# A change to a kernel

A Trainium2 kernel in Tile for eight cores. Each change is traced through the code before it is run; then its result is given, and at the end why.

## The inputs

From the reference program:

~~~python
kernel_name = 'mk_flamingo_gated_d1_seqx_r4_959515'
~~~

The reference program's inputs, by name, type and shape, before any split over the cores:

~~~text
x: bfloat16 [4, 512, 512]
ctx_1024: bfloat16 [4, 512, 256]
g_xattn: bfloat16 [1]
g_ffn: bfloat16 [1]
L0_xattn_Wq: bfloat16 [128, 256]
L0_xattn_bq: bfloat16 [128]
L0_xattn_Wk: bfloat16 [128, 256]
L0_xattn_bk: bfloat16 [128]
L0_ffn_router_w: bfloat16 [8, 512]
L0_ffn_shared_gate: bfloat16 [352, 512]
L0_ffn_shared_up: bfloat16 [352, 512]
L0_ffn_shared_down: bfloat16 [512, 352]
L0_ffn_w_gate: bfloat16 [8, 352, 512]
L0_ffn_w_up: bfloat16 [8, 352, 512]
L0_ffn_w_down: bfloat16 [8, 512, 352]
~~~

## The kernel

This version passes the check below.

~~~python
import numpy as np
import ml_dtypes
from concourse import mybir
from concourse.replica_groups import get_cc_xor_peer_info
BF = mybir.dt.bfloat16
F32 = mybir.dt.float32
ALU = mybir.AluOpType
ACTF = mybir.ActivationFunctionType
AX = mybir.AxisListType
ENG = mybir.EngineType
C = 64
E = 8
PAIR = ("core_a", "core_b")
WIN = (0, 128, 224)
def input_shard_spec():
    return {
        "x": (PAIR, "hbm", None),
        "ctx_1024": (PAIR, None, None),
    }
def kernel(tc, ins, outs):
    nc = tc.nc
    out = outs[0]
    consts_np = np.zeros((128, 512), np.float32)
    consts_np[:, 0:128] = np.eye(128)
    consts_np[:, 128:256] = np.triu(np.ones((128, 128)))
    consts_np[:, 256:384] = 1.0
    consts_np[:, 384:512] = 1.0 + np.arange(128)[None, :]
    table = nc.inline_tensor(consts_np.astype(ml_dtypes.bfloat16))
    with (
        tc.sbuf_pool(name="sb", bufs=1) as sb,
        tc.sbuf_pool(name="wk", bufs=4) as wk,
        tc.psum_pool(name="psa", bufs=2) as psa,
        tc.psum_pool(name="ps", bufs=6) as ps,
    ):
        def T(shape, dt, name):
            return sb.tile(shape, dt, name=name)
        def bank(dt=F32):
            return ps.tile([128, 512 if dt == F32 else 1024], dt, tag="B", name="bank")
        def abank():
            return psa.tile([128, 512], F32, tag="A", name="abank")
        cst = T([128, 512], BF, "cst")
        ident, tri, ones, iota = (cst[:, i * 128:(i + 1) * 128] for i in range(4))
        ctxT = T([128, 2, 512], BF, "ctxT")
        wqk = T([128, 2, 256], BF, "wqk")
        xT = T([128, 4, 256], BF, "xT")
        x = T([128, 2, 512], BF, "x")
        rw = T([8, 512], BF, "rw")
        bq = T([128, 1], BF, "bq")
        gg = T([128, 2], BF, "gg")
        sgT = T([128, 4, 352], BF, "sgT")
        suT = T([128, 4, 352], BF, "suT")
        sdT = T([128, 3, 512], BF, "sdT")
        wgT = T([128, 4, E * 352], BF, "wgT")
        wuT = T([128, 4, E * 352], BF, "wuT")
        wdT = T([128, 3, E * 512], BF, "wdT")
        xin = ins["x"][0]
        nc.sync.dma_start_transpose(out=ctxT[:], in_=ins["ctx_1024"][0])
        nc.scalar.dma_start(out=wqk[:, 0, :], in_=ins["L0_xattn_Wq"][:, :])
        nc.scalar.dma_start(out=wqk[:, 1, :], in_=ins["L0_xattn_Wk"][:, :])
        warm = T([128, 1], F32, "warm")
        nc.vector.memset(warm[:], 0.0)
        nc.scalar.activation(warm[:], warm[:], ACTF.Exp)
        nc.gpsimd.dma_start(out=bq[:], in_=ins["L0_xattn_bq"][:].rearrange("(p o) -> p o", o=1))
        nc.gpsimd.dma_start(out=cst[:], in_=table[:, :])
        nc.gpsimd.dma_start(out=gg[:, 0:1], in_=ins["g_xattn"][:].partition_broadcast(128))
        nc.gpsimd.dma_start(out=gg[:, 1:2], in_=ins["g_ffn"][:].partition_broadcast(128))
        nc.sync.dma_start(out=x[:], in_=xin.rearrange("(t p) n -> p t n", p=128))
        nc.sync.dma_start(out=rw[:], in_=ins["L0_ffn_router_w"][:, :])
        nc.sync.dma_start_transpose(out=xT[:], in_=xin)
        nc.sync.dma_start_transpose(out=sgT[:], in_=ins["L0_ffn_shared_gate"][:, :])
        nc.sync.dma_start_transpose(out=suT[:], in_=ins["L0_ffn_shared_up"][:, :])
        sdown = ins["L0_ffn_shared_down"]
        nc.sync.dma_start_transpose(out=sdT[:, 0:2, :], in_=sdown[:, 0:256])
        nc.sync.dma_start_transpose(out=sdT[:, 2:3, :], in_=sdown[:, 224:352])
        gate = ins["L0_ffn_w_gate"].rearrange("e i h -> (e i) h")
        up = ins["L0_ffn_w_up"].rearrange("e i h -> (e i) h")
        down = ins["L0_ffn_w_down"].rearrange("e h i -> (e h) i")
        def load_gu(a, b):
            nc.sync.dma_start_transpose(out=wgT[:, :, a * 352:b * 352], in_=gate[a * 352:b * 352, :])
            nc.sync.dma_start_transpose(out=wuT[:, :, a * 352:b * 352], in_=up[a * 352:b * 352, :])
        def load_d(a, b):
            nc.sync.dma_start_transpose(out=wdT[:, 0:2, a * 512:b * 512], in_=down[a * 512:b * 512, 0:256])
            nc.sync.dma_start_transpose(out=wdT[:, 2:3, a * 512:b * 512], in_=down[a * 512:b * 512, 224:352])
        load_gu(0, 2)
        load_d(0, 2)
        load_gu(2, 4)
        load_d(2, 4)
        load_gu(4, 8)
        load_d(4, 8)
        half = T([128, 2], F32, "half")
        nc.gpsimd.memset(half[:], -0.5)
        pA = bank()
        for ci in range(2):
            nc.tensor.matmul(pA[:, ci * 256:(ci + 1) * 256], wqk[:, 0, ci * 128:(ci + 1) * 128], wqk[:, 1, :],
                             start=True, stop=True)
        A = T([128, 2, 256], BF, "A")
        nc.vector.tensor_copy(A[:], pA[:].rearrange("p (i c) -> p i c", i=2))
        pu_ = bank()
        for cj in range(2):
            nc.tensor.matmul(pu_[:, cj:cj + 1], wqk[:, 1, cj * 128:(cj + 1) * 128], bq[:], start=True, stop=True)
        ub = T([128, 2], F32, "ub")
        nc.vector.tensor_copy(ub[:], pu_[:, 0:2])
        Bq = T([128, 2, 512], BF, "Bq")
        for cj in range(2):
            p = bank()
            for ci in range(2):
                nc.tensor.matmul(p[:], A[:, ci, cj * 128:(cj + 1) * 128], ctxT[:, ci, :], start=ci == 0, stop=ci == 1)
            if cj == 0:
                nc.scalar.activation(Bq[:, 0, :], p[:], ACTF.Identity, bias=ub[:, 0:1])
            else:
                nc.vector.tensor_scalar(Bq[:, 1, :], p[:], ub[:, 1:2], None, ALU.add)
        pT = T([128, 4, 512], BF, "pT")
        pn = T([128, 4, 512], BF, "pn")
        ens = []
        for m in range(4):
            en = bank()
            for cj in range(2):
                nc.tensor.matmul(en[:], Bq[:, cj, m * 128:(m + 1) * 128], ctxT[:, cj, :], start=cj == 0, stop=cj == 1)
            ens.append(en)
        for m in range(4):
            nm = wk.tile([128, 1], F32, name="nm")
            nc.vector.tensor_reduce(nm[:], ens[m][:], AX.X, ALU.max, negate=True)
            pe = wk.tile([128, 512], BF, name="pe")
            sm = wk.tile([128, 1], F32, name="sm")
            nc.scalar.activation(pe[:], ens[m][:], ACTF.Exp, bias=nm[:], accum_out=sm[:])
            rc = wk.tile([128, 1], F32, name="rc")
            nc.vector.reciprocal(rc[:], sm[:])
            nc.vector.tensor_scalar(pn[:, m, :], pe[:], rc[:], None, ALU.mult)
            pt = bank(BF)
            for n in range(4):
                nc.tensor.transpose(pt[:, n * 128:(n + 1) * 128], pn[:, m, n * 128:(n + 1) * 128], ident)
            src = pt[:, 0:512].rearrange("p (n m) -> p n m", n=4)
            if m % 2 == 0:
                nc.scalar.copy(pT[:, :, m * 128:(m + 1) * 128], src)
            else:
                nc.vector.tensor_copy(pT[:, :, m * 128:(m + 1) * 128], src)
        tg = T([128, 2], F32, "tg")
        nc.scalar.activation(tg[:], gg[:], ACTF.Tanh)
        htg = T([128, 1], F32, "htg")
        nc.vector.tensor_scalar(htg[:], tg[:, 1:2], 0.5, None, ALU.mult)
        mv = T([128, 2, 2], F32, "mv")
        for t in range(2):
            st = wk.tile([128, 6], F32, name="st")
            nc.vector.bn_stats(st[:], x[:, t, :])
            nc.vector.bn_aggr(mv[:, t, :], st[:])
        ve = T([128, 2], F32, "ve")
        nc.vector.tensor_scalar(ve[:], mv[:, :, 1], 1e-5, None, ALU.add)
        rs = T([128, 2], F32, "rs")
        nc.gpsimd.tensor_tensor(rs[:], ve[:], half[:], ALU.pow)
        sa = T([128, 2], F32, "sa")
        nc.vector.tensor_scalar(sa[:], rs[:], tg[:, 0:1], None, ALU.mult)
        sb_ = T([128, 2], F32, "sb_")
        nc.vector.scalar_tensor_tensor(sb_[:], mv[:, :, 0], -1.0, sa[:], ALU.mult, ALU.mult)
        xb = T([128, 2, 512], F32, "xb")
        for t in range(2):
            nc.gpsimd.tensor_scalar(xb[:, t, :], x[:, t, :], sb_[:, t:t + 1], None, ALU.add)
        RG = T([128, 4, 18], BF, "RG")
        nc.gpsimd.memset(RG[:, :, 8:9], 1.0)
        prw = bank(BF)
        for k in range(4):
            nc.tensor.transpose(prw[:, k * E:(k + 1) * E], rw[0:E, k * 128:(k + 1) * 128], ident[0:E, 0:E])
        nc.vector.tensor_copy(RG[:, :, 0:E], prw[:, 0:4 * E].rearrange("p (k e) -> p k e", k=4))
        pws = bank()
        for k in range(4):
            nc.tensor.matmul(pws[:, 0:E], ones, RG[:, k, 0:E], start=k == 0, stop=k == 3)
        nws = T([128, E], F32, "nws")
        nc.vector.tensor_scalar(nws[:], pws[:, 0:E], -1.0 / 512, None, ALU.mult)
        pG = bank()
        for n in range(4):
            for m in range(4):
                nc.tensor.matmul(pG[:, n * 9:(n + 1) * 9], pn[:, m, n * 128:(n + 1) * 128], RG[:, m, 0:9],
                                 start=m == 0, stop=m == 3)
        nc.vector.tensor_copy(RG[:, :, 9:18], pG[:, 0:36].rearrange("p (n e) -> p n e", n=4))
        plg = bank()
        for l in range(2):
            for n in range(4):
                nc.tensor.matmul(plg[:, l * 18:(l + 1) * 18], xT[:, n, l * 128:(l + 1) * 128], RG[:, n, :],
                                 start=n == 0, stop=n == 3)
        lr = T([128, 36], F32, "lr")
        nc.vector.tensor_copy(lr[:], plg[:, 0:36])
        lt = T([128, 2, 9], F32, "lt")
        lg = T([128, 2, E], F32, "lg")
        mx = T([128, 2, E], F32, "mx")
        for l in range(2):
            nc.vector.scalar_tensor_tensor(lt[:, l, :], lr[:, l * 18 + 9:l * 18 + 18], sa[:, l:l + 1],
                                           lr[:, l * 18:l * 18 + 9], ALU.mult, ALU.add)
            nc.vector.scalar_tensor_tensor(lg[:, l, :], nws[:], lt[:, l, 8:9], lt[:, l, 0:8], ALU.mult, ALU.add)
            nc.vector.max(mx[:, l, :], lg[:, l, :])
        mask = T([128, 2, E], BF, "mask")
        nc.vector.tensor_tensor(mask[:], lg[:], mx[:, :, 1:2].broadcast_to((128, 2, E)), ALU.is_ge)
        mk = mask[:].rearrange("p t e -> p (t e)")
        pps = bank()
        nc.tensor.matmul(pps[:, 0:2 * E], tri, mk, start=True, stop=True)
        slot = T([128, 2, E], BF, "slot")
        nc.vector.tensor_tensor(slot[:].rearrange("p t e -> p (t e)"), pps[:, 0:2 * E], mk, ALU.mult)
        S = T([128, 2, E, C], BF, "S")
        xm = [abank() for _ in range(2)]
        for l in range(2):
            for m in range(4):
                ms = slice(m * 128, (m + 1) * 128)
                for n in range(4):
                    nc.tensor.matmul(xm[l][:, ms], xT[:, n, l * 128:(l + 1) * 128], pT[:, n, ms],
                                     start=n == 0, stop=n == 3)
        x1 = T([128, 2, 512], BF, "x1")
        s1 = T([128, 2], F32, "s1")
        s2 = T([128, 2], F32, "s2")
        for l in range(2):
            nc.vector.scalar_tensor_tensor(x1[:, l, :], xm[l][:], sa[:, l:l + 1], xb[:, l, :], ALU.mult, ALU.add,
                                           accum_out=s1[:, l:l + 1])
            sq = wk.tile([128, 512], BF, name="sq")
            nc.scalar.activation(sq[:], x1[:, l, :], ACTF.Square, accum_out=s2[:, l:l + 1])
        mean = T([128, 2], F32, "mean")
        nc.vector.tensor_scalar(mean[:], s1[:], 1.0 / 512, None, ALU.mult)
        m2 = T([128, 2], F32, "m2")
        nc.vector.tensor_tensor(m2[:], mean[:], mean[:], ALU.mult)
        nc.vector.tensor_scalar(m2[:], m2[:], -1e-5, None, ALU.add)
        var = T([128, 2], F32, "var")
        nc.vector.scalar_tensor_tensor(var[:], s2[:], 1.0 / 512, m2[:], ALU.mult, ALU.subtract)
        r2 = T([128, 2], F32, "r2")
        nc.gpsimd.tensor_tensor(r2[:], var[:], half[:], ALU.pow)
        xn = T([128, 2, 512], BF, "xn")
        for l in range(2):
            nc.vector.tensor_scalar(xn[:, l, :], x1[:, l, :], mean[:, l:l + 1], r2[:, l:l + 1],
                                    ALU.subtract, ALU.mult)
        xnT = T([128, 4, 256], BF, "xnT")
        for l in range(2):
            pt = bank(BF)
            for k in range(4):
                nc.tensor.transpose(pt[:, k * 128:(k + 1) * 128], xn[:, l, k * 128:(k + 1) * 128], ident)
            src = pt[:, 0:512].rearrange("p (n m) -> p n m", n=4)
            if l == 0:
                nc.scalar.copy(xnT[:, :, l * 128:(l + 1) * 128], src)
            else:
                nc.vector.tensor_copy(xnT[:, :, l * 128:(l + 1) * 128], src)
        for t in range(2):
            nc.vector.tensor_tensor(S[:, t], iota[:, 0:C].unsqueeze(1).broadcast_to((128, E, C)),
                                    slot[:, t, :].unsqueeze(2).broadcast_to((128, E, C)), ALU.is_equal)
        ex = T([128, 2, E], F32, "ex")
        nbm = T([128, 2], F32, "nbm")
        es = T([128, 2], F32, "es")
        nc.vector.scalar_tensor_tensor(nbm[:], mx[:, :, 0], -1.0, r2[:], ALU.mult, ALU.mult)
        for l in range(2):
            nc.scalar.activation(ex[:, l, :], lg[:, l, :], ACTF.Exp, bias=nbm[:, l:l + 1], scale=r2[:, l:l + 1],
                                 accum_out=es[:, l:l + 1])
        nc.vector.reciprocal(es[:], es[:])
        comb = T([128, 2, E], BF, "comb")
        nc.vector.tensor_tensor(comb[:], ex[:], es[:].unsqueeze(2).broadcast_to((128, 2, E)), ALU.mult)
        SW = T([128, 2, E, C], BF, "SW")
        for t in range(2):
            nc.gpsimd.tensor_tensor(SW[:, t], S[:, t], comb[:, t, :].unsqueeze(2).broadcast_to((128, E, C)), ALU.mult)
        c1 = T([128, 2], F32, "c1")
        nc.gpsimd.tensor_scalar(c1[:], r2[:], tg[:, 1:2], None, ALU.mult)
        c2 = T([128, 2], F32, "c2")
        nc.gpsimd.tensor_tensor(c2[:], mean[:], c1[:], ALU.mult)
        nc.gpsimd.tensor_scalar(c1[:], c1[:], 1.0, None, ALU.add)
        base = T([128, 2, 512], F32, "base")
        for l in range(2):
            nc.gpsimd.tensor_scalar(base[:, l, :], x1[:, l, :], c1[:, l:l + 1], c2[:, l:l + 1],
                                    ALU.mult, ALU.subtract)
        nc.gpsimd.memset(sdT[0:32, 2, :], 0.0)
        for a, b in ((0, 2), (2, 4), (4, 8)):
            nc.gpsimd.memset(wdT[0:32, 2, a * 512:b * 512], 0.0)
        acc = [abank() for _ in range(2)]
        xg = T([128, 4, E, 2, C], BF, "xg")
        ST = T([128, 2, 4, 128], BF, "ST")
        heS = T([128, 3, 256], BF, "heS")
        hes, des = {}, {}
        def gate_up(e, ts):
            n = C * len(ts)
            pg = bank()
            pu = bank() if len(ts) == 2 else pg
            uo = 0 if len(ts) == 2 else 3 * n
            for p, o, wt in ((pg, 0, wgT), (pu, uo, wuT)):
                for w in range(3):
                    for k in range(4):
                        nc.tensor.matmul(p[:, o + w * n:o + (w + 1) * n],
                                         wt[:, k, e * 352 + WIN[w]:e * 352 + WIN[w] + 128],
                                         xg[:, k, e, ts[0]:ts[-1] + 1, :].rearrange("p t c -> p (t c)"),
                                         start=k == 0, stop=k == 3)
            th = wk.tile([128, 3, len(ts), C], BF, name=f"the{len(ts)}")
            he = wk.tile([128, 3, len(ts), C], BF, name=f"he{len(ts)}", bufs=6)
            nc.scalar.activation(th[:].rearrange("p w t c -> p (w t c)"), pg[:, 0:3 * n], ACTF.Tanh, scale=0.5)
            nc.vector.scalar_tensor_tensor(he[:].rearrange("p w t c -> p (w t c)"),
                                           th[:].rearrange("p w t c -> p (w t c)"), 1.0,
                                           pu[:, uo:uo + 3 * n], ALU.add, ALU.mult)
            for i, t in enumerate(ts):
                hes[e, t] = he[:, :, i, :]
        def down_proj(q, t):
            p = bank()
            for w in range(3):
                for i in range(2):
                    e = 2 * q + i
                    nc.tensor.matmul(p[i * C:(i + 1) * C, :], hes[e, t][:, w, :], wdT[:, w, e * 512:(e + 1) * 512],
                                     start=w == 0, stop=w == 2)
            de = wk.tile([128, 512], BF, name="de")
            if t:
                nc.vector.tensor_copy(de[:], p[:])
            else:
                nc.scalar.copy(de[:], p[:])
            des[q, t] = de
        def combine(q, t):
            nc.tensor.matmul(acc[t][:], ST[:, t, q, :], des[q, t][:], start=False, stop=q == 3, skip_group_check=True)
        part = [T([128, 512], BF, f"part{t}") for t in range(2)]
        def finish(t, lo, hi):
            nc.vector.scalar_tensor_tensor(part[t][:, lo:hi], acc[t][:, lo:hi], htg[:], base[:, t, lo:hi],
                                           ALU.mult, ALU.add)
        with tc.manual_schedule(engines={ENG.PE}):
            for w in range(3):
                p = bank()
                for gi, wt in ((0, sgT), (1, suT)):
                    for k in range(4):
                        nc.tensor.matmul(p[:, gi * 256:(gi + 1) * 256], wt[:, k, WIN[w]:WIN[w] + 128], xnT[:, k, :],
                                         start=k == 0, stop=k == 3)
                th = wk.tile([128, 256], BF, name="th")
                nc.scalar.activation(th[:], p[:, 0:256], ACTF.Tanh, scale=0.5)
                nc.vector.scalar_tensor_tensor(heS[:, w, :], th[:], 1.0, p[:, 256:512], ALU.add, ALU.mult)
            for t in range(2):
                for k in range(4):
                    p = bank()
                    nc.tensor.matmul(p[:], xn[:, t, k * 128:(k + 1) * 128], S[:, t].rearrange("p e c -> p (e c)"),
                                     start=True, stop=True)
                    src = p[:].rearrange("p (e c) -> p e c", e=E)
                    if k % 2:
                        nc.scalar.copy(xg[:, k, :, t, :], src)
                    else:
                        nc.vector.tensor_copy(xg[:, k, :, t, :], src)
            for t in range(2):
                for w in range(3):
                    nc.tensor.matmul(acc[t][:], heS[:, w, t * 128:(t + 1) * 128], sdT[:, w, :], start=w == 0,
                                     stop=False, skip_group_check=True)
            gate_up(0, (0, 1))
            for t in range(2):
                pt = bank(BF)
                for q in range(4):
                    nc.tensor.transpose(pt[:, q * 128:(q + 1) * 128],
                                        SW[:, t, 2 * q:2 * q + 2, :].rearrange("p e c -> p (e c)"), ident)
                src = pt[:, 0:512].rearrange("p (n m) -> p n m", n=4)
                if t == 0:
                    nc.scalar.copy(ST[:, t], src)
                else:
                    nc.vector.tensor_copy(ST[:, t], src)
            gate_up(1, (0, 1))
            gate_up(2, (0, 1))
            down_proj(0, 0)
            down_proj(0, 1)
            gate_up(3, (0, 1))
            combine(0, 0)
            combine(0, 1)
            gate_up(4, (0,))
            down_proj(1, 0)
            down_proj(1, 1)
            gate_up(5, (0,))
            combine(1, 0)
            combine(1, 1)
            gate_up(6, (0,))
            gate_up(7, (0,))
            down_proj(2, 0)
            gate_up(4, (1,))
            combine(2, 0)
            down_proj(3, 0)
            gate_up(5, (1,))
            combine(3, 0)
            finish(0, 0, 512)
            gate_up(6, (1,))
            gate_up(7, (1,))
            down_proj(2, 1)
            combine(2, 1)
            down_proj(3, 1)
            combine(3, 1)
            finish(1, 0, 256)
            finish(1, 256, 512)
        every = T([128, 8, 2, 512], BF, "every")
        outv = out.rearrange("b (hh t p) n -> t p (b hh) n", p=128, t=2)
        cuts = ((0, 0, 512), (1, 0, 256), (1, 256, 512))
        with tc.collective(replica_groups=[list(range(8))], shared_outs=[every[:]], sems=3) as cc:
            for arm in tc.SwitchCoreId([ENG.Pool, ENG.SP], n=128):
                rank = arm.logical % 8
                root = arm.logical - rank
                if rank:
                    to = get_cc_xor_peer_info(arm.logical, rank)
                    for sem, (t, lo, hi) in zip(cc.sems, cuts):
                        cc.remote_dma(every[:, rank, t, lo:hi], part[t][:, lo:hi], remote_sem=sem, pid=to.peer_pid,
                                      routing_id=to.peer_routing_id, dma_engine_mask=to.peer_dma_mask)
                else:
                    total = sum(bin(get_cc_xor_peer_info(root + r, r).peer_dma_mask).count("1") for r in range(1, 8))
                    cc.wait_entry_barrier(synchronizes=[every[:]])
                    for sem, (t, lo, hi) in zip(cc.sems, cuts):
                        nc.sync.dma_start(out=outv[t, :, 0, lo:hi], in_=part[t][:, lo:hi])
                        cc.wait_inc(sem, total, acquire=[every[:, 1:8, t, lo:hi]])
                        nc.sync.dma_start(out=outv[t, :, 1:8, lo:hi], in_=every[:, 1:8, t, lo:hi])
~~~

## The check

Each version is built for the chip and then run in the instruction-level simulator with its race detector on. The run must end, and the outputs must be finite and agree with the reference within bounds. A version can fail by a data race, a semaphore race, a deadlock, NaN or inf, wrong values, a read of memory that it has not written, or a refusal by the build. The simulator fills memory that was never written with NaN and refuses most reads of bytes that still belong to an earlier tile. Tile gives a tile its slot at its first write; tiles of one tag take their slots in the order in which the code first writes them, while other ready work may be reordered; a deadlock over slots is found when the kernel is built.

## Change 1, to the kernel above

~~~diff
--- before.py
+++ after.py
@@ -1,5 +1,6 @@
 import numpy as np
 import ml_dtypes
+import concourse.bass as bass
 from concourse import mybir
 from concourse.replica_groups import get_cc_xor_peer_info
 BF = mybir.dt.bfloat16
@@ -12,6 +13,7 @@
 E = 8
 PAIR = ("core_a", "core_b")
 WIN = (0, 128, 224)
+FIRST, LATER = (0, 128, 256), (-32, 96, 224)
 def input_shard_spec():
     return {
         "x": (PAIR, "hbm", None),
@@ -57,6 +59,8 @@
         nc.sync.dma_start_transpose(out=ctxT[:], in_=ins["ctx_1024"][0])
         nc.scalar.dma_start(out=wqk[:, 0, :], in_=ins["L0_xattn_Wq"][:, :])
         nc.scalar.dma_start(out=wqk[:, 1, :], in_=ins["L0_xattn_Wk"][:, :])
+        zero = T([128, 512], BF, "zero")
+        nc.vector.memset(zero[:], 0.0)
         warm = T([128, 1], F32, "warm")
         nc.vector.memset(warm[:], 0.0)
         nc.scalar.activation(warm[:], warm[:], ACTF.Exp)
@@ -69,172 +73,202 @@
         nc.sync.dma_start_transpose(out=xT[:], in_=xin)
         nc.sync.dma_start_transpose(out=sgT[:], in_=ins["L0_ffn_shared_gate"][:, :])
         nc.sync.dma_start_transpose(out=suT[:], in_=ins["L0_ffn_shared_up"][:, :])
-        sdown = ins["L0_ffn_shared_down"]
-        nc.sync.dma_start_transpose(out=sdT[:, 0:2, :], in_=sdown[:, 0:256])
-        nc.sync.dma_start_transpose(out=sdT[:, 2:3, :], in_=sdown[:, 224:352])
         gate = ins["L0_ffn_w_gate"].rearrange("e i h -> (e i) h")
         up = ins["L0_ffn_w_up"].rearrange("e i h -> (e i) h")
         down = ins["L0_ffn_w_down"].rearrange("e h i -> (e h) i")
+        def rows384(m, a, b, shift):
+            w = m[a:b, :]
+            return bass.AP(tensor=w.tensor, offset=w.offset - shift, ap=[w.ap[0], [1, 384]])
         def load_gu(a, b):
             nc.sync.dma_start_transpose(out=wgT[:, :, a * 352:b * 352], in_=gate[a * 352:b * 352, :])
             nc.sync.dma_start_transpose(out=wuT[:, :, a * 352:b * 352], in_=up[a * 352:b * 352, :])
         def load_d(a, b):
-            nc.sync.dma_start_transpose(out=wdT[:, 0:2, a * 512:b * 512], in_=down[a * 512:b * 512, 0:256])
-            nc.sync.dma_start_transpose(out=wdT[:, 2:3, a * 512:b * 512], in_=down[a * 512:b * 512, 224:352])
-        load_gu(0, 2)
+            nc.sync.dma_start_transpose(out=wdT[:, :, a * 512:b * 512], in_=rows384(down, a * 512, b * 512, 32 if a else 0))
+        sdown = ins["L0_ffn_shared_down"]
+        nc.sync.dma_start_transpose(out=sdT[:, 0:2, :], in_=sdown[:, 0:256])
+        nc.sync.dma_start_transpose(out=sdT[:, 2:3, :], in_=sdown[:, 224:352])
+        load_gu(0, 3)
         load_d(0, 2)
-        load_gu(2, 4)
+        load_gu(3, 5)
         load_d(2, 4)
-        load_gu(4, 8)
-        load_d(4, 8)
+        load_gu(5, 8)
+        load_d(4, 6)
+        load_d(6, 8)
         half = T([128, 2], F32, "half")
         nc.gpsimd.memset(half[:], -0.5)
-        pA = bank()
-        for ci in range(2):
-            nc.tensor.matmul(pA[:, ci * 256:(ci + 1) * 256], wqk[:, 0, ci * 128:(ci + 1) * 128], wqk[:, 1, :],
-                             start=True, stop=True)
-        A = T([128, 2, 256], BF, "A")
-        nc.vector.tensor_copy(A[:], pA[:].rearrange("p (i c) -> p i c", i=2))
-        pu_ = bank()
-        for cj in range(2):
-            nc.tensor.matmul(pu_[:, cj:cj + 1], wqk[:, 1, cj * 128:(cj + 1) * 128], bq[:], start=True, stop=True)
-        ub = T([128, 2], F32, "ub")
-        nc.vector.tensor_copy(ub[:], pu_[:, 0:2])
-        Bq = T([128, 2, 512], BF, "Bq")
-        for cj in range(2):
-            p = bank()
-            for ci in range(2):
-                nc.tensor.matmul(p[:], A[:, ci, cj * 128:(cj + 1) * 128], ctxT[:, ci, :], start=ci == 0, stop=ci == 1)
-            if cj == 0:
-                nc.scalar.activation(Bq[:, 0, :], p[:], ACTF.Identity, bias=ub[:, 0:1])
-            else:
-                nc.vector.tensor_scalar(Bq[:, 1, :], p[:], ub[:, 1:2], None, ALU.add)
+        RG = T([128, 4, 18], BF, "RG")
+        nc.gpsimd.memset(RG[:, :, 8:9], 1.0)
+        def dummy(n, p):
+            for _ in range(n):
+                nc.tensor.matmul(p[:], zero[:, 0:128], zero[:], start=True, stop=True)
         pT = T([128, 4, 512], BF, "pT")
         pn = T([128, 4, 512], BF, "pn")
-        ens = []
-        for m in range(4):
-            en = bank()
-            for cj in range(2):
-                nc.tensor.matmul(en[:], Bq[:, cj, m * 128:(m + 1) * 128], ctxT[:, cj, :], start=cj == 0, stop=cj == 1)
-            ens.append(en)
-        for m in range(4):
-            nm = wk.tile([128, 1], F32, name="nm")
-            nc.vector.tensor_reduce(nm[:], ens[m][:], AX.X, ALU.max, negate=True)
-            pe = wk.tile([128, 512], BF, name="pe")
-            sm = wk.tile([128, 1], F32, name="sm")
-            nc.scalar.activation(pe[:], ens[m][:], ACTF.Exp, bias=nm[:], accum_out=sm[:])
-            rc = wk.tile([128, 1], F32, name="rc")
-            nc.vector.reciprocal(rc[:], sm[:])
-            nc.vector.tensor_scalar(pn[:, m, :], pe[:], rc[:], None, ALU.mult)
-            pt = bank(BF)
-            for n in range(4):
-                nc.tensor.transpose(pt[:, n * 128:(n + 1) * 128], pn[:, m, n * 128:(n + 1) * 128], ident)
-            src = pt[:, 0:512].rearrange("p (n m) -> p n m", n=4)
-            if m % 2 == 0:
-                nc.scalar.copy(pT[:, :, m * 128:(m + 1) * 128], src)
-            else:
-                nc.vector.tensor_copy(pT[:, :, m * 128:(m + 1) * 128], src)
+        A = T([128, 2, 256], BF, "A")
+        ub = T([128, 2], F32, "ub")
+        Bq = T([128, 2, 512], BF, "Bq")
+        nws = T([128, E], F32, "nws")
+        sx2 = T([128, 2], F32, "sx2")
         tg = T([128, 2], F32, "tg")
-        nc.scalar.activation(tg[:], gg[:], ACTF.Tanh)
         htg = T([128, 1], F32, "htg")
-        nc.vector.tensor_scalar(htg[:], tg[:, 1:2], 0.5, None, ALU.mult)
-        mv = T([128, 2, 2], F32, "mv")
-        for t in range(2):
-            st = wk.tile([128, 6], F32, name="st")
-            nc.vector.bn_stats(st[:], x[:, t, :])
-            nc.vector.bn_aggr(mv[:, t, :], st[:])
-        ve = T([128, 2], F32, "ve")
-        nc.vector.tensor_scalar(ve[:], mv[:, :, 1], 1e-5, None, ALU.add)
-        rs = T([128, 2], F32, "rs")
-        nc.gpsimd.tensor_tensor(rs[:], ve[:], half[:], ALU.pow)
-        sa = T([128, 2], F32, "sa")
-        nc.vector.tensor_scalar(sa[:], rs[:], tg[:, 0:1], None, ALU.mult)
-        sb_ = T([128, 2], F32, "sb_")
-        nc.vector.scalar_tensor_tensor(sb_[:], mv[:, :, 0], -1.0, sa[:], ALU.mult, ALU.mult)
-        xb = T([128, 2, 512], F32, "xb")
-        for t in range(2):
-            nc.gpsimd.tensor_scalar(xb[:, t, :], x[:, t, :], sb_[:, t:t + 1], None, ALU.add)
-        RG = T([128, 4, 18], BF, "RG")
-        nc.gpsimd.memset(RG[:, :, 8:9], 1.0)
-        prw = bank(BF)
-        for k in range(4):
-            nc.tensor.transpose(prw[:, k * E:(k + 1) * E], rw[0:E, k * 128:(k + 1) * 128], ident[0:E, 0:E])
-        nc.vector.tensor_copy(RG[:, :, 0:E], prw[:, 0:4 * E].rearrange("p (k e) -> p k e", k=4))
-        pws = bank()
-        for k in range(4):
-            nc.tensor.matmul(pws[:, 0:E], ones, RG[:, k, 0:E], start=k == 0, stop=k == 3)
-        nws = T([128, E], F32, "nws")
-        nc.vector.tensor_scalar(nws[:], pws[:, 0:E], -1.0 / 512, None, ALU.mult)
-        pG = bank()
-        for n in range(4):
-            for m in range(4):
-                nc.tensor.matmul(pG[:, n * 9:(n + 1) * 9], pn[:, m, n * 128:(n + 1) * 128], RG[:, m, 0:9],
-                                 start=m == 0, stop=m == 3)
-        nc.vector.tensor_copy(RG[:, :, 9:18], pG[:, 0:36].rearrange("p (n e) -> p n e", n=4))
-        plg = bank()
-        for l in range(2):
-            for n in range(4):
-                nc.tensor.matmul(plg[:, l * 18:(l + 1) * 18], xT[:, n, l * 128:(l + 1) * 128], RG[:, n, :],
-                                 start=n == 0, stop=n == 3)
-        lr = T([128, 36], F32, "lr")
-        nc.vector.tensor_copy(lr[:], plg[:, 0:36])
-        lt = T([128, 2, 9], F32, "lt")
-        lg = T([128, 2, E], F32, "lg")
-        mx = T([128, 2, E], F32, "mx")
-        for l in range(2):
-            nc.vector.scalar_tensor_tensor(lt[:, l, :], lr[:, l * 18 + 9:l * 18 + 18], sa[:, l:l + 1],
-                                           lr[:, l * 18:l * 18 + 9], ALU.mult, ALU.add)
-            nc.vector.scalar_tensor_tensor(lg[:, l, :], nws[:], lt[:, l, 8:9], lt[:, l, 0:8], ALU.mult, ALU.add)
-            nc.vector.max(mx[:, l, :], lg[:, l, :])
-        mask = T([128, 2, E], BF, "mask")
-        nc.vector.tensor_tensor(mask[:], lg[:], mx[:, :, 1:2].broadcast_to((128, 2, E)), ALU.is_ge)
-        mk = mask[:].rearrange("p t e -> p (t e)")
-        pps = bank()
-        nc.tensor.matmul(pps[:, 0:2 * E], tri, mk, start=True, stop=True)
-        slot = T([128, 2, E], BF, "slot")
-        nc.vector.tensor_tensor(slot[:].rearrange("p t e -> p (t e)"), pps[:, 0:2 * E], mk, ALU.mult)
-        S = T([128, 2, E, C], BF, "S")
-        xm = [abank() for _ in range(2)]
-        for l in range(2):
-            for m in range(4):
-                ms = slice(m * 128, (m + 1) * 128)
-                for n in range(4):
-                    nc.tensor.matmul(xm[l][:, ms], xT[:, n, l * 128:(l + 1) * 128], pT[:, n, ms],
-                                     start=n == 0, stop=n == 3)
+        lx = T([128, 2, 9], F32, "lx")
         x1 = T([128, 2, 512], BF, "x1")
         s1 = T([128, 2], F32, "s1")
         s2 = T([128, 2], F32, "s2")
-        for l in range(2):
-            nc.vector.scalar_tensor_tensor(x1[:, l, :], xm[l][:], sa[:, l:l + 1], xb[:, l, :], ALU.mult, ALU.add,
-                                           accum_out=s1[:, l:l + 1])
-            sq = wk.tile([128, 512], BF, name="sq")
-            nc.scalar.activation(sq[:], x1[:, l, :], ACTF.Square, accum_out=s2[:, l:l + 1])
-        mean = T([128, 2], F32, "mean")
-        nc.vector.tensor_scalar(mean[:], s1[:], 1.0 / 512, None, ALU.mult)
-        m2 = T([128, 2], F32, "m2")
-        nc.vector.tensor_tensor(m2[:], mean[:], mean[:], ALU.mult)
-        nc.vector.tensor_scalar(m2[:], m2[:], -1e-5, None, ALU.add)
-        var = T([128, 2], F32, "var")
-        nc.vector.scalar_tensor_tensor(var[:], s2[:], 1.0 / 512, m2[:], ALU.mult, ALU.subtract)
-        r2 = T([128, 2], F32, "r2")
-        nc.gpsimd.tensor_tensor(r2[:], var[:], half[:], ALU.pow)
+        S = T([128, 2, E, C], BF, "S")
         xn = T([128, 2, 512], BF, "xn")
-        for l in range(2):
-            nc.vector.tensor_scalar(xn[:, l, :], x1[:, l, :], mean[:, l:l + 1], r2[:, l:l + 1],
-                                    ALU.subtract, ALU.mult)
         xnT = T([128, 4, 256], BF, "xnT")
-        for l in range(2):
-            pt = bank(BF)
+        def small(name, n=2):
+            return T([128, n], F32, name)
+        with tc.manual_schedule(engines={ENG.PE, ENG.DVE, ENG.Activation}):
+            dummy(9, abank())
+            pA = bank()
+            for ci in range(2):
+                nc.tensor.matmul(pA[:, ci * 256:(ci + 1) * 256], wqk[:, 0, ci * 128:(ci + 1) * 128], wqk[:, 1, :],
+                                 start=True, stop=True)
+            pu_ = bank()
+            for cj in range(2):
+                nc.tensor.matmul(pu_[:, cj:cj + 1], wqk[:, 1, cj * 128:(cj + 1) * 128], bq[:], start=True, stop=True)
+            nc.vector.tensor_copy(A[:, 0, :], pA[:, 0:256])
+            nc.scalar.copy(A[:, 1, :], pA[:, 256:512])
+            nc.vector.tensor_copy(ub[:], pu_[:, 0:2])
+            for hn in range(2):
+                p = bank()
+                hs = slice(hn * 256, (hn + 1) * 256)
+                for cj in range(2):
+                    for ci in range(2):
+                        nc.tensor.matmul(p[:, cj * 256:(cj + 1) * 256], A[:, ci, cj * 128:(cj + 1) * 128],
+                                         ctxT[:, ci, hs], start=ci == 0, stop=ci == 1)
+                nc.scalar.activation(Bq[:, 0, hs], p[:, 0:256], ACTF.Identity, bias=ub[:, 0:1])
+                nc.vector.tensor_scalar(Bq[:, 1, hs], p[:, 256:512], ub[:, 1:2], None, ALU.add)
+                sq = wk.tile([128, 512], BF, name="sq")
+                nc.scalar.activation(sq[:], x[:, hn, :], ACTF.Square, accum_out=sx2[:, hn:hn + 1])
+            nc.scalar.activation(tg[:], gg[:], ACTF.Tanh)
+            ens = []
+            for m in range(4):
+                en = bank()
+                for cj in range(2):
+                    nc.tensor.matmul(en[:], Bq[:, cj, m * 128:(m + 1) * 128], ctxT[:, cj, :],
+                                     start=cj == 0, stop=cj == 1)
+                ens.append(en)
+                if m == 1:
+                    prw = bank(BF)
+                    for k in range(4):
+                        nc.tensor.transpose(prw[:, k * E:(k + 1) * E], rw[0:E, k * 128:(k + 1) * 128],
+                                            ident[0:E, 0:E])
+            nms, pes, sms = {}, {}, {}
+            def top(m):
+                nms[m] = wk.tile([128, 1], F32, name="nm")
+                nc.vector.tensor_reduce(nms[m][:], ens[m][:], AX.X, ALU.max, negate=True)
+                pes[m] = wk.tile([128, 512], BF, name="pe")
+                sms[m] = wk.tile([128, 1], F32, name="sm")
+                nc.scalar.activation(pes[m][:], ens[m][:], ACTF.Exp, bias=nms[m][:], accum_out=sms[m][:])
+            pts = {}
+            def norm(m):
+                rc = wk.tile([128, 1], F32, name="rc")
+                nc.vector.reciprocal(rc[:], sms[m][:])
+                nc.vector.tensor_scalar(pn[:, m, :], pes[m][:], rc[:], None, ALU.mult)
+                pts[m] = bank(BF)
+                for n in range(4):
+                    nc.tensor.transpose(pts[m][:, n * 128:(n + 1) * 128], pn[:, m, n * 128:(n + 1) * 128], ident)
+            def turn(m, eng, lo=0, hi=4):
+                src = pts[m][:, lo * 128:hi * 128].rearrange("p (n m) -> p n m", m=128)
+                eng(pT[:, lo:hi, m * 128:(m + 1) * 128], src)
+            top(0)
+            nc.vector.tensor_copy(RG[:, :, 0:E], prw[:, 0:4 * E].rearrange("p (k e) -> p k e", k=4))
+            top(1)
+            pws = bank()
             for k in range(4):
-                nc.tensor.transpose(pt[:, k * 128:(k + 1) * 128], xn[:, l, k * 128:(k + 1) * 128], ident)
-            src = pt[:, 0:512].rearrange("p (n m) -> p n m", n=4)
-            if l == 0:
-                nc.scalar.copy(xnT[:, :, l * 128:(l + 1) * 128], src)
-            else:
-                nc.vector.tensor_copy(xnT[:, :, l * 128:(l + 1) * 128], src)
-        for t in range(2):
-            nc.vector.tensor_tensor(S[:, t], iota[:, 0:C].unsqueeze(1).broadcast_to((128, E, C)),
-                                    slot[:, t, :].unsqueeze(2).broadcast_to((128, E, C)), ALU.is_equal)
+                nc.tensor.matmul(pws[:, 0:E], ones, RG[:, k, 0:E], start=k == 0, stop=k == 3)
+            for l in range(2):
+                for n in range(4):
+                    nc.tensor.matmul(pws[:, 8 + l * 9:17 + l * 9], xT[:, n, l * 128:(l + 1) * 128], RG[:, n, 0:9],
+                                     start=n == 0, stop=n == 3)
+            top(2)
+            nc.vector.tensor_copy(lx[:].rearrange("p t e -> p (t e)"), pws[:, 8:26])
+            nc.vector.tensor_scalar(nws[:], pws[:, 0:E], -1.0 / 512, None, ALU.mult)
+            norm(0)
+            top(3)
+            norm(1)
+            mean1, q1, ve, rs, sa = small("mean1"), small("q1"), small("ve"), small("rs"), small("sa")
+            nc.vector.tensor_scalar(mean1[:], lx[:, :, 8], 1.0 / 512, None, ALU.mult)
+            nc.vector.tensor_tensor(q1[:], mean1[:], mean1[:], ALU.mult)
+            nc.vector.tensor_scalar(q1[:], q1[:], -1e-5, None, ALU.add)
+            nc.vector.scalar_tensor_tensor(ve[:], sx2[:], 1.0 / 512, q1[:], ALU.mult, ALU.subtract)
+            nc.gpsimd.tensor_tensor(rs[:], ve[:], half[:], ALU.pow)
+            norm(2)
+            turn(0, nc.scalar.copy)
+            turn(1, nc.vector.tensor_copy)
+            norm(3)
+            turn(2, nc.scalar.copy)
+            nc.vector.tensor_scalar(sa[:], rs[:], tg[:, 0:1], None, ALU.mult)
+            xm = [abank() for _ in range(2)]
+            def cross(m):
+                ms = slice(m * 128, (m + 1) * 128)
+                for l in range(2):
+                    for n in range(4):
+                        nc.tensor.matmul(xm[l][:, ms], xT[:, n, l * 128:(l + 1) * 128], pT[:, n, ms],
+                                         start=n == 0, stop=n == 3)
+            pG = bank()
+            for n in range(4):
+                for m in range(4):
+                    nc.tensor.matmul(pG[:, n * 9:(n + 1) * 9], pn[:, m, n * 128:(n + 1) * 128], RG[:, m, 0:9],
+                                     start=m == 0, stop=m == 3)
+            turn(3, nc.vector.tensor_copy)
+            nc.vector.tensor_copy(RG[:, :, 9:18], pG[:, 0:36].rearrange("p (n e) -> p n e", n=4))
+            cross(0)
+            cross(1)
+            cross(2)
+            cross(3)
+            plg = bank()
+            for l in range(2):
+                for n in range(4):
+                    nc.tensor.matmul(plg[:, l * 9:(l + 1) * 9], xT[:, n, l * 128:(l + 1) * 128], RG[:, n, 9:18],
+                                     start=n == 0, stop=n == 3)
+            dmy = bank()
+            dummy(3, dmy)
+            for l in range(2):
+                nc.vector.scalar_tensor_tensor(x1[:, l, :], xm[l][:], sa[:, l:l + 1], x[:, l, :], ALU.mult, ALU.add,
+                                               accum_out=s1[:, l:l + 1])
+                sq = wk.tile([128, 512], BF, name="sq")
+                nc.scalar.activation(sq[:], x1[:, l, :], ACTF.Square, accum_out=s2[:, l:l + 1])
+            lt = T([128, 2, 9], F32, "lt")
+            lg = T([128, 2, E], F32, "lg")
+            mx = T([128, 2, E], F32, "mx")
+            mask = T([128, 2, E], BF, "mask")
+            slot = T([128, 2, E], BF, "slot")
+            mean, m2, var, r2 = small("mean"), small("m2"), small("var"), small("r2")
+            for l in range(2):
+                nc.vector.scalar_tensor_tensor(lt[:, l, :], plg[:, l * 9:l * 9 + 9], sa[:, l:l + 1], lx[:, l, :],
+                                               ALU.mult, ALU.add)
+            nc.vector.tensor_scalar(mean[:], s1[:], 1.0 / 512, None, ALU.mult)
+            nc.vector.tensor_tensor(m2[:], mean[:], mean[:], ALU.mult)
+            nc.vector.tensor_scalar(m2[:], m2[:], -1e-5, None, ALU.add)
+            nc.vector.scalar_tensor_tensor(var[:], s2[:], 1.0 / 512, m2[:], ALU.mult, ALU.subtract)
+            nc.gpsimd.tensor_tensor(r2[:], var[:], half[:], ALU.pow)
+            for l in range(2):
+                nc.vector.scalar_tensor_tensor(lg[:, l, :], nws[:], lt[:, l, 8:9], lt[:, l, 0:8], ALU.mult, ALU.add)
+                nc.vector.max(mx[:, l, :], lg[:, l, :])
+            nc.vector.tensor_tensor(mask[:], lg[:], mx[:, :, 1:2].broadcast_to((128, 2, E)), ALU.is_ge)
+            mk = mask[:].rearrange("p t e -> p (t e)")
+            pps = bank()
+            nc.tensor.matmul(pps[:, 0:2 * E], tri, mk, start=True, stop=True)
+            dummy(3, dmy)
+            nc.vector.tensor_tensor(slot[:].rearrange("p t e -> p (t e)"), pps[:, 0:2 * E], mk, ALU.mult)
+            for l in range(2):
+                nc.vector.tensor_scalar(xn[:, l, :], x1[:, l, :], mean[:, l:l + 1], r2[:, l:l + 1],
+                                        ALU.subtract, ALU.mult)
+            nc.gpsimd.tensor_tensor(S[:, 1], iota[:, 0:C].unsqueeze(1).broadcast_to((128, E, C)),
+                                    slot[:, 1, :].unsqueeze(2).broadcast_to((128, E, C)), ALU.is_equal)
+            for l in range(2):
+                pt = bank(BF)
+                for k in range(4):
+                    nc.tensor.transpose(pt[:, k * 128:(k + 1) * 128], xn[:, l, k * 128:(k + 1) * 128], ident)
+                src = pt[:, 0:512].rearrange("p (n m) -> p n m", n=4)
+                nc.scalar.copy(xnT[:, 0:2, l * 128:(l + 1) * 128], src[:, 0:2])
+                nc.vector.tensor_copy(xnT[:, 2:4, l * 128:(l + 1) * 128], src[:, 2:4])
+            nc.vector.tensor_tensor(S[:, 0], iota[:, 0:C].unsqueeze(1).broadcast_to((128, E, C)),
+                                    slot[:, 0, :].unsqueeze(2).broadcast_to((128, E, C)), ALU.is_equal)
+        nc.vector.tensor_scalar(htg[:], tg[:, 1:2], 0.5, None, ALU.mult)
         ex = T([128, 2, E], F32, "ex")
         nbm = T([128, 2], F32, "nbm")
         es = T([128, 2], F32, "es")
@@ -248,18 +282,22 @@
         SW = T([128, 2, E, C], BF, "SW")
         for t in range(2):
             nc.gpsimd.tensor_tensor(SW[:, t], S[:, t], comb[:, t, :].unsqueeze(2).broadcast_to((128, E, C)), ALU.mult)
-        c1 = T([128, 2], F32, "c1")
-        nc.gpsimd.tensor_scalar(c1[:], r2[:], tg[:, 1:2], None, ALU.mult)
-        c2 = T([128, 2], F32, "c2")
-        nc.gpsimd.tensor_tensor(c2[:], mean[:], c1[:], ALU.mult)
-        nc.gpsimd.tensor_scalar(c1[:], c1[:], 1.0, None, ALU.add)
+        c1, c2, sh = small("c1"), small("c2"), small("sh")
+        nc.vector.tensor_scalar(c1[:], r2[:], tg[:, 1:2], None, ALU.mult)
+        nc.vector.tensor_tensor(c2[:], mean[:], c1[:], ALU.mult)
+        nc.vector.tensor_tensor(sh[:], mean1[:], sa[:], ALU.mult)
+        nc.vector.tensor_tensor(c2[:], c2[:], sh[:], ALU.add)
+        nc.vector.tensor_scalar(c1[:], c1[:], 1.0, None, ALU.add)
         base = T([128, 2, 512], F32, "base")
         for l in range(2):
             nc.gpsimd.tensor_scalar(base[:, l, :], x1[:, l, :], c1[:, l:l + 1], c2[:, l:l + 1],
                                     ALU.mult, ALU.subtract)
         nc.gpsimd.memset(sdT[0:32, 2, :], 0.0)
-        for a, b in ((0, 2), (2, 4), (4, 8)):
-            nc.gpsimd.memset(wdT[0:32, 2, a * 512:b * 512], 0.0)
+        for a, b in ((0, 2), (2, 4), (4, 6), (6, 8)):
+            if a:
+                nc.gpsimd.memset(wdT[0:32, 0, a * 512:b * 512], 0.0)
+            else:
+                nc.gpsimd.memset(wdT[96:128, 2, a * 512:b * 512], 0.0)
         acc = [abank() for _ in range(2)]
         xg = T([128, 4, E, 2, C], BF, "xg")
         ST = T([128, 2, 4, 128], BF, "ST")
@@ -267,6 +305,7 @@
         hes, des = {}, {}
         def gate_up(e, ts):
             n = C * len(ts)
+            win = LATER if e >= 2 else FIRST
             pg = bank()
             pu = bank() if len(ts) == 2 else pg
             uo = 0 if len(ts) == 2 else 3 * n
@@ -274,7 +313,7 @@
                 for w in range(3):
                     for k in range(4):
                         nc.tensor.matmul(p[:, o + w * n:o + (w + 1) * n],
-                                         wt[:, k, e * 352 + WIN[w]:e * 352 + WIN[w] + 128],
+                                         wt[:, k, e * 352 + win[w]:e * 352 + win[w] + 128],
                                          xg[:, k, e, ts[0]:ts[-1] + 1, :].rearrange("p t c -> p (t c)"),
                                          start=k == 0, stop=k == 3)
             th = wk.tile([128, 3, len(ts), C], BF, name=f"the{len(ts)}")
~~~

### Trace

1. The hunks in order.
 - Import of `bass`; new tuples `FIRST, LATER`.
 - New SBUF tile `zero` [128,512] bf16, memset on VectorE.
 - `rows384` builds a DRAM access pattern; `load_d` becomes one transpose per range. The ranges become gu (0,3),(3,5),(5,8) and d (0,2),(2,4),(4,6),(6,8). The sdT loads stay before them.
 - The attention, router and normalisation code moves into `tc.manual_schedule` over PE, DVE and Activation. `dummy` matmuls go to one `abank` and to `dmy`. `bn_stats`, `xb`, `mv` and `lr` go; `lx`, `sx2`, `mean1` come. `S[:, 1]` moves to GpSimd.
 - `c1`, `c2` move to VectorE, with a new term `sh`.
 - The wdT memsets change partitions and blocks.
 - `gate_up` takes `win` per expert.

2. `rows384`: is any element out of bounds? `down` is 4096 rows of 352. For (0,2), shift 0, rows 0 to 1023 and 384 columns end at 1023*352+383 = 360479, well inside 1441792. For (2,4), shift 32, the first element is 1024*352-32, which is positive. For (6,8) the last is 4095*352-32+383 = 1441791, the last element. The source rows overlap by 32; the Trainium skill's DMA page objects to repeated destination elements and allows a repeating source. The destination `wdT[:, :, a*512:b*512]` is [128,3,1024], matching 384 x 1024. The row counts 1024, 1056 and 704 are multiples of 16, the dtype is 2-byte, the issuer is SP, and the offset of -32 elements is bf16-aligned. In bounds.

3. Do gate/up windows and down rows agree? For e=0 FIRST, window 2 covers gate columns 256..383, so rows 96..127 hold expert 1's units 0..31. `wdT[p,2]` is down column 256+p, and for p of 96 and over `memset(wdT[96:128, 2, ...])` makes it zero. For e=1 the window ends at 352+384 = 736, inside `load_gu(0, 3)`, which fills 0..1055. For e=2 LATER, window 0 starts at 704-32 = 672; rows 0..31 are expert 1's tail. `wdT[p,0]` is down column p-32, with 0:32 memset to zero; `wdT[p,1]` is 96+p and `wdT[p,2]` is 224+p, equal to LATER's windows 96 and 224. For e=5 the start is 1728, in the (3,5) load. For e=7 the end is 2464+352 = 2816, the tile's width. Foreign rows are finite products times zero. The shared expert keeps `WIN` with `sdT[0:32, 2]` zeroed. Each unit is counted once.

4. Who orders the memset against the DMA on the same bytes? Both are accesses to the tile wdT, traced load first, memset second, matmul third, so the write-after-write and read-after-write edges exist. The memset blocks are the four load blocks; starts 0 and 96 with 32 partitions are quadrant blocks.

5. Attention head. `A` is the same two halves of `pA`, copied by VectorE and ScalarE. Could the two collide in one PSUM bank? Both read tile `pA`, and same-bank accesses of two engines within a tensor are serialised automatically. The same holds for `p` (Bq) and `pt` (xnT). `Bq[:, cj, hs]` contracts ci over `A[:, ci, cj*128..]` with `ctxT[:, ci, hs]`; bias column cj as before. Each group closes before the next start in its bank, and, by the Trainium skill's PSUM page, a start clears bits but not data, so `p[:, 0:256]` survives.

6. `pws` now holds three groups: 0:8, 8:17, 17:26. They run one after another, with disjoint columns, so nothing half-summed is cleared. `RG[:, n, 0:9]` needs column 8, from `memset(RG[:, :, 8:9], 1.0)` traced earlier, and 0:8 from the prw copy, also earlier. `lx` = pws 8:26 as (2,9): index 8 is the sum of x over 512 features.

7. Statistics: `mean1` = sum/512; `q1` = mean² - 1e-5; `ve` = sx2/512 - q1 = variance + 1e-5. This matches the removed bn path. `sx2` comes from Square with an fp32 accumulator, both columns written at hn 0 and 1 before use. `lt` = plg*sa + lx reproduces the old lr halves; `plg` now has 9 columns per l, from `RG[:, n, 9:18]`, written from pG. One PSUM input per VectorE instruction.

8. Is dropping `xb` right? New x1 = old x1 + sh per row, sh = mean1*sa. `xn` subtracts the row mean, so the shift cancels and the variance is unchanged. The old base was x1o(1+g) - mo*g. Substituting x1o = x1 - sh and mo = mean - sh gives x1(1+g) - mean*g - sh. The code has c2 = mean*g, then `c2 + sh`, and only then c1 += 1. Equal. The router logits never used the shift, before or after.

9. Could fixed order on three engines deadlock over banks? Tag B has 6 slots. First writes: pA, pu_, p, p, en0, en1 fill six. `prw` is seventh and needs pA free: its last readers are the A copies, earlier on both engines. en2 needs pu_ free (ub copy, earlier) and en3 the first p (Bq reads, earlier). Live then: en0, en1, prw, en2, en3. At `pws`, top(0), top(1) and the prw copy precede, so a slot is free. In the middle, pts[0..2] with en3 gone after top(3) make three. At the end, plg, dmy and pps make three, then two pt. No first write needs a later instruction's release.

10. Tag A has 2 slots: the dummy tile has no reader and ends with its ninth matmul. xm[0] and xm[1] follow, then acc[0] and acc[1] after the x1 reads. wk tags nm, pe, sm, rc and sq each make four tiles with bufs 4, so no reuse is tight.

11. Do the engine orders cross? PE waits for the RG copy before pws; on VectorE that copy follows only top(0)'s reduce and needs prw, written before en2 on PE. VectorE's `sa` waits GpSimd `rs`, whose input `ve` is earlier on VectorE, and `tg`, early on ScalarE. cross(3) waits turn(3), ahead of the pG copy on VectorE; that copy waits pG, ahead of cross on PE. `xn` waits GpSimd r2, fed by `var` earlier. The GpSimd `S[:, 1]` waits `slot`, and nothing before it on VectorE waits for S. The code order satisfies every edge.

12. Dummy matmuls: `zero` is written first; the output is 512 fp32, one bank. Rewrites of `dmy` are by PE alone and unread.

13. GpSimd `is_equal`: its operands iota, slot and S are SBUF bf16, so no PSUM is touched. The Trainium skill does not say which compare ops this engine takes; tensor_tensor on it is an ordinary instruction. This stays a small residual risk. GpSimd reads `slot` made by VectorE, ordered by the tile edge.

14. Space: `xb` (4096 bytes) leaves, `zero` (1024) and tens of bytes enter; usage falls. Names used after the block (`sa`, `mean1`, `mean`, `r2`, `lg`, `mx`, `tg`) are all assigned inside it or before. The collective section is untouched.

15. Weighing: no fault was reached. The riskiest new access is the overlapping-row read by `rows384` with the spilled windows; it closes on the last index 1441791 and on `memset(wdT[96:128, 2, ...])` and `memset(wdT[0:32, 0, ...])`. What remains is builder acceptance of that pattern and of the GpSimd compare. The forecast is a pass.

Verdict before the run: it passes the check (chance of passing: 84 in 100).

### Result

The version was refused by the build.

~~~text
AssertionError: tensor_tensor on nc.gpsimd: is_equal with in0 dt.bfloat16, in1 dt.bfloat16 and out dt.bfloat16 has no Pool-engine datapath: with a floating-point out the Pool engine runs only pow, or add, subtract and mult on floating-point inputs (neuron-cc: NCC_IBIR766 "the Pool engine only supports pow/add/subtract/mult for float TensorTensor", or NCC_IXCG966 / NCC_IXCG083 when in0 is a 32- or 64-bit integer); use nc.vector.tensor_tensor
~~~

## Trying a fix

The message refuses an `is_equal` `tensor_tensor` on `nc.gpsimd` whose in0, in1 and out are all bfloat16. With a floating-point out the Pool engine runs only pow, or add, subtract and mult. The one such line is `nc.gpsimd.tensor_tensor(S[:, 1], iota[:, 0:C]...`, which compares `iota` with `slot`; step 13 of the trace left it as a residual risk. The change set it off by moving the second half of `S` from VectorE, where both halves were built. One repair is to put this compare on an engine that has it, and the message names `nc.vector.tensor_tensor`. Keeping the line in its place leaves the rest of the schedule alone. The other `tensor_tensor` lines on `nc.gpsimd` use pow on float32 (`rs`, `r2`) or mult on bfloat16 (`SW`), which are in the allowed list.

~~~diff
--- before.py
+++ after.py
@@ -258,5 +258,5 @@
                 nc.vector.tensor_scalar(xn[:, l, :], x1[:, l, :], mean[:, l:l + 1], r2[:, l:l + 1],
                                         ALU.subtract, ALU.mult)
-            nc.gpsimd.tensor_tensor(S[:, 1], iota[:, 0:C].unsqueeze(1).broadcast_to((128, E, C)),
+            nc.vector.tensor_tensor(S[:, 1], iota[:, 0:C].unsqueeze(1).broadcast_to((128, E, C)),
                                     slot[:, 1, :].unsqueeze(2).broadcast_to((128, E, C)), ALU.is_equal)
             for l in range(2):
~~~

The compare now runs where `S[:, 0]` is already built the same way, so the refusal goes. In the manual order of VectorE it follows `slot` and `xn`, and waits for nothing written later; the `xnT` copies behind it need the transposes of `xn` and, as in step 5, the ScalarE copy that reads the same bank before each. No tile or bank is added. The remaining risk is a second fault that the refusal hid, chiefly in the `rows384` transposes over overlapping rows or the bank order inside the manual block. Chance of passing: 84 in 100.

The patched version passed the check.

The run confirms that the compare was what the build refused, and that the rest of change 1, `rows384` and the manual order included, passes with it; the patched version was not run on a chip. The patch cures the fault. It gives up the move of `S[:, 1]` to GpSimd and keeps the rest of the change. The compare could also stand beside the one for `S[:, 0]`, after the `xnT` copies.

## Why change 1 failed

The operation and the dtypes together decide whether the Pool engine can run a `tensor_tensor`; the rule comes from the build's message. Before the change, the loop over t issued the compare for both halves on `nc.vector`, so the limit was never met. The Pool `tensor_tensor` calls of that version, `c2` among them, used operations that the rule allows.

On a chip. The build refuses this version, so no program exists and nothing reaches a chip.

The trace in hindsight. Step 13 reached the deciding line but left it open: "tensor_tensor on it is an ordinary instruction. This stays a small residual risk." It checked memory space and ordering, then took an engine that runs `tensor_tensor` to be likely to run it with this ALU operation too. The code gave a hint: every GpSimd `tensor_tensor` before the change used `ALU.pow` or `ALU.mult`, while `is_equal` and `is_ge` stood on `nc.vector`. That usage suggests the limit but does not prove it.

Step 15 ranks the `rows384` read as the riskiest access, leaves the GpSimd compare open, and still forecasts a pass. The count of step 10 for `sq` holds: two tiles come from the Bq loop and two from the x1 loop, so its 4 bufs are never reused. The bounds arithmetic of step 2 recounts correctly. Step 11 says that the RG copy follows "only top(0)'s reduce" on VectorE; the copies into `A[:, 0, :]` and `ub` and the two writes of `Bq[:, 1, hs]` also stand before it. They need nothing that PE issues after `pws`, so its conclusion is unchanged. The refused build tested none of the run-time arguments of steps 4 to 12; the patched version ran those lines together and passed, which proves no single step alone.

To carry over. When a change moves a `tensor_tensor` to `nc.gpsimd`, check the ALU operation together with the input and output dtypes, not only the memory: with a floating-point out the message allows pow, or add, subtract and mult on floating-point inputs.
